# A change to a kernel

A Trainium2 kernel in Tile for eight cores. Each change is traced through the code before it is run; then its result is given, and at the end why.

## The inputs

From the reference program:

~~~python
kernel_name = 'mk_prb_d1_jaxref_r4_e6328b'
~~~

The reference program's inputs, by name, type and shape, before any split over the cores:

~~~text
L0_attn_x: bfloat16 [2, 2048, 256]
L0_attn_W_in: bfloat16 [256, 1024]
L0_attn_conv_w: bfloat16 [4, 1, 512]
L0_attn_conv_b: bfloat16 [512]
L0_attn_W_x: bfloat16 [512, 96]
L0_attn_W_dt: bfloat16 [64, 512]
L0_attn_b_dt: bfloat16 [512]
L0_attn_A_log: bfloat16 [512, 16]
L0_attn_D: bfloat16 [512]
L0_attn_W_out: bfloat16 [512, 256]
L0_ffn_gate_w: bfloat16 [15, 256]
L0_ffn_fc1_w: bfloat16 [15, 512, 256]
L0_ffn_fc1_b: bfloat16 [15, 512]
L0_ffn_geglu_mult: bfloat16 [15, 256]
L0_ffn_fc2_w: bfloat16 [15, 256, 256]
L0_ffn_fc2_b: bfloat16 [15, 256]
L0_ffn_s_fc1_w: bfloat16 [1024, 256]
L0_ffn_s_fc1_b: bfloat16 [1024]
L0_ffn_s_geglu_mult: bfloat16 [512]
L0_ffn_s_fc2_w: bfloat16 [256, 512]
L0_ffn_s_fc2_b: bfloat16 [256]
~~~

## The kernel

This version passes the check below.

~~~python
from contextlib import ExitStack
import numpy as np
import concourse.bass as bass
from concourse import mybir
BF = mybir.dt.bfloat16
F32 = mybir.dt.float32
ACT = mybir.ActivationFunctionType
ALU = mybir.AluOpType
ENG = mybir.EngineType
GROUPS = [list(range(8))]
ALL8 = ("core_a", "core_b", "hbm")
E = 15
NS = 16
def input_shard_spec():
    return {
        "L0_attn_A_log": (("core_b", "hbm"), None),
        "L0_ffn_fc1_w": (None, ("core_b", "hbm"), None),
        "L0_ffn_fc2_w": (None, ("core_b", "hbm"), None),
        "L0_ffn_s_fc1_w": (ALL8, None),
        "L0_ffn_s_fc2_w": (ALL8, None),
    }
def kernel(tc, ins, outs):
    nc = tc.nc
    with ExitStack() as ctx:
        ctx.enter_context(tc.manual_schedule(engines={ENG.PE, ENG.Activation, ENG.DVE, ENG.Pool, ENG.SP}))
        body(tc, nc, ins, outs, ctx)
def body(tc, nc, ins, outs, ctx):
    x = ins["L0_attn_x"]
    out = outs[0]
    const = ctx.enter_context(tc.sbuf_pool(name="const", bufs=1))
    dram = ctx.enter_context(tc.tile_pool(name="dram", bufs=1, space=bass.MemoryType.DRAM))
    accp = ctx.enter_context(tc.psum_pool(name="accp", bufs=1))
    psp = ctx.enter_context(tc.psum_pool(name="psp", bufs=4))
    yps = ctx.enter_context(tc.psum_pool(name="yps", bufs=2))
    ffp = ctx.enter_context(tc.sbuf_pool(name="ffp", bufs=3))
    cbp = ctx.enter_context(tc.sbuf_pool(name="cbp", bufs=4))
    ectx = ExitStack()
    early_pool = ectx.enter_context(tc.sbuf_pool(name="early_pool", bufs=1, side="right"))
    fctx = ExitStack()
    front = fctx.enter_context(tc.sbuf_pool(name="front", bufs=1))
    def ps(shape, dt, name):
        return psp.tile(shape, dt, name=name, tag="ps")
    def ps2(shape, dt, name):
        return yps.tile(shape, dt, name=name, tag="py")
    win = front.tile([128, 2, 512], BF, name="win")
    win2 = const.tile([128, 2, 512], BF, name="win2")
    s1r = front.tile([128, 256], BF, name="s1r")
    s2r = front.tile([32, 512], BF, name="s2r")
    gw = front.tile([15, 256], BF, name="gw")
    wx = front.tile([128, 4, 96], BF, name="wx")
    nc.sync.dma_start(out=s1r[:], in_=ins["L0_ffn_s_fc1_w"][:, :])
    nc.scalar.dma_start(out=gw[:], in_=ins["L0_ffn_gate_w"][:, :])
    ident = const.tile([128, 128], BF, name="ident")
    nc.gpsimd.memset(ident[:], 0.0)
    nc.gpsimd.affine_select(out=ident[:], in_=ident[:], compare_op=ALU.not_equal, fill=1.0,
                            base=0, pattern=[[-1, 128]], channel_multiplier=1)
    v1 = front.tile([56, 128], BF, name="v1")
    nc.gpsimd.dma_start(out=v1[0:16, :], in_=ins["L0_attn_conv_w"].rearrange("k o (m p) -> (k o m) p", p=128))
    nc.gpsimd.dma_start(out=v1[16:20, :], in_=ins["L0_attn_conv_b"].rearrange("(m p) -> m p", p=128))
    pid = nc.partition_id()
    q = pid % 4
    b = pid // 4
    xt = const.tile([128, 4, 256], BF, name="xt")
    xv = x.rearrange("b (c q p) d -> q b c p d", c=4, q=4)
    nc.sync.dma_start(out=xt[:], in_=xv[bass.ds(q, 1), bass.ds(b, 1)].rearrange("q b c p d -> p (q b c) d"))
    xh = front.tile([12, 256], BF, name="xh")
    xrows = x.rearrange("b t d -> (b t) d")
    r0 = b * 2048 + q * 128
    for c in range(4):
        rr = bass.ds((r0 + 4093) % 4096, 3) if c == 0 else bass.ds(r0 + (c * 512 - 3), 3)
        (nc.scalar if c < 2 else nc.gpsimd).dma_start(out=xh[3 * c:3 * c + 3, :], in_=xrows[rr, :])
    tab = np.ones((8, 12, 1), np.float32)
    tab[0, 0:3] = 0.0
    tab[4, 0:3] = 0.0
    masks = nc.inline_tensor(tab, name="halo_masks")
    hm = front.tile([12, 1], F32, name="hm")
    nc.scalar.dma_start(out=hm[:], in_=masks[bass.ds(pid, 1)].rearrange("a p o -> (a p) o"))
    nc.gpsimd.dma_start(out=v1[40:56, :], in_=ins["L0_ffn_geglu_mult"][bass.ds(b * 7, 8)].rearrange("e (m p) -> (e m) p", p=128))
    nc.gpsimd.dma_start(out=v1[20:24, :], in_=ins["L0_attn_b_dt"].rearrange("(m p) -> m p", p=128))
    nc.gpsimd.dma_start(out=v1[24:28, :], in_=ins["L0_attn_D"].rearrange("(m p) -> m p", p=128))
    nc.gpsimd.dma_start(out=v1[28:36, :], in_=ins["L0_ffn_s_fc1_b"].rearrange("(m p) -> m p", p=128))
    nc.gpsimd.dma_start(out=v1[36:40, :], in_=ins["L0_ffn_s_geglu_mult"].rearrange("(m p) -> m p", p=128))
    fc1r = front.tile([128, 8, 256], BF, name="fc1r")
    fc2r = front.tile([128, 4, 256], BF, name="fc2r")
    f1 = ins["L0_ffn_fc1_w"]
    f2 = ins["L0_ffn_fc2_w"]
    def load_half(hf):
        nc.sync.dma_start(out=fc1r[:, 4 * hf:4 * hf + 4, :], in_=f1[bass.ds(b * 7 + 4 * hf, 4)].rearrange("e r d -> r e d"))
        nc.sync.dma_start(out=fc2r[:, 2 * hf:2 * hf + 2, :],
                          in_=f2[bass.ds(b * 7 + 4 * hf, 4)].rearrange("e d f -> (e d) f").rearrange("(i p) f -> p i f", p=128))
    winv = ins["L0_attn_W_in"].rearrange("(k p) n -> p k n", p=128)
    nc.sync.dma_start(out=win[:], in_=winv[:, :, 0:512])
    nc.sync.dma_start(out=s2r[:], in_=ins["L0_ffn_s_fc2_w"][:, :])
    load_half(0)
    nc.sync.dma_start(out=wx[:], in_=ins["L0_attn_W_x"].rearrange("(m p) n -> p m n", p=128))
    wdt = front.tile([64, 512], BF, name="wdt")
    nc.sync.dma_start(out=wdt[:], in_=ins["L0_attn_W_dt"][:, :])
    alog = front.tile([128, NS], BF, name="alog")
    nc.sync.dma_start(out=alog[:], in_=ins["L0_attn_A_log"][:, :])
    v2 = front.tile([60, 128], BF, name="v2")
    nc.sync.dma_start(out=v2[:], in_=ins["L0_ffn_fc1_b"].rearrange("e (m p) -> (e m) p", p=128))
    wout = const.tile([128, 4, 256], BF, name="wout")
    nc.sync.dma_start(out=wout[:], in_=ins["L0_attn_W_out"].rearrange("(m p) n -> p m n", p=128))
    load_half(1)
    nc.sync.dma_start(out=win2[:], in_=winv[:, :, 512:1024])
    b2 = const.tile([16, 256], BF, name="b2")
    nc.sync.dma_start(out=b2[0:15, :], in_=ins["L0_ffn_fc2_b"][:, :])
    nc.sync.dma_start(out=b2[15:16, :], in_=ins["L0_ffn_s_fc2_b"].rearrange("(o n) -> o n", o=1))
    st = front.tile([128, 5, 6], F32, name="st")
    mv = front.tile([128, 5, 2], F32, name="mv")
    rstd = front.tile([128, 4], F32, name="rstd")
    rsth = front.tile([12, 1], F32, name="rsth")
    xn = front.tile([128, 4, 256], BF, name="xn")
    xnh = front.tile([12, 256], BF, name="xnh")
    comb = const.tile([128, 4, 16], BF, name="comb")
    nc.vector.memset(comb[:, :, 15:16], 1.0)
    for c in range(4):
        nc.vector.bn_stats(out=st[:, c, :], in_=xt[:, c, :])
    for c in range(4):
        nc.vector.bn_aggr(out=mv[:, c, :], in_=st[:, c, :])
    nc.vector.tensor_scalar(out=rstd[:], in0=mv[:, 0:4, 1], scalar1=1e-5, scalar2=None, op0=ALU.add)
    nc.scalar.activation(out=rstd[:], in_=rstd[:], func=ACT.Sqrt)
    nc.vector.bn_stats(out=st[0:12, 4, :], in_=xh[:])
    nc.vector.reciprocal(out=rstd[:], in_=rstd[:])
    for c in range(4):
        nc.vector.tensor_scalar(out=xn[:, c, :], in0=xt[:, c, :], scalar1=mv[:, c, 0:1], scalar2=rstd[:, c:c + 1],
                                op0=ALU.subtract, op1=ALU.mult)
        if c == 0:
            nc.vector.bn_aggr(out=mv[0:12, 4, :], in_=st[0:12, 4, :])
        elif c == 1:
            nc.vector.tensor_scalar(out=rsth[:], in0=mv[0:12, 4, 1:2], scalar1=1e-5, scalar2=None, op0=ALU.add)
            nc.scalar.activation(out=rsth[:], in_=rsth[:], func=ACT.Sqrt)
    nc.vector.reciprocal(out=rsth[:], in_=rsth[:])
    nc.vector.tensor_tensor(out=rsth[:], in0=rsth[:], in1=hm[:], op=ALU.mult)
    nc.vector.tensor_scalar(out=xnh[:], in0=xh[:], scalar1=mv[0:12, 4, 0:1], scalar2=rsth[:],
                            op0=ALU.subtract, op1=ALU.mult)
    stage = [const.tile([128, 1152 if i == 0 else 768], BF, name="stage%d" % i) for i in range(4)]
    wag = [const.tile([128, 8, 1152 if i == 0 else 768], BF, name="wag%d" % i) for i in range(4)]
    vt = const.tile([128, 56], F32, name="vt")
    mult = vt[:, 40:56].rearrange("p (e k) -> p k e", k=2)
    pss = ps([128, 384], BF, "pss")
    for k in range(2):
        nc.tensor.transpose(pss[:, k * 128:(k + 1) * 128], s1r[:, k * 128:(k + 1) * 128], ident[:])
    pg = ps2([128, 2, 16], BF, "pg")
    for k in range(2):
        nc.tensor.transpose(pg[:, k, 0:15], gw[:, k * 128:(k + 1) * 128], ident[0:15, 0:15])
    gT = front.tile([128, 2, 15], BF, name="gT")
    nc.scalar.copy(out=gT[:], in_=pg[:, :, 0:15])
    def piece_transposes(i):
        pp = (ps if i == 0 else ps2)([128, 768], BF, "pp")
        for k in range(2):
            for e in range(2):
                o = (k * 2 + e) * 128
                nc.tensor.transpose(pp[:, o:o + 128], fc1r[:, 2 * i + e, k * 128:(k + 1) * 128], ident[:])
        for k in range(2):
            nc.tensor.transpose(pp[:, 512 + k * 128:640 + k * 128], fc2r[:, i, k * 128:(k + 1) * 128], ident[:])
        return pp
    def piece_store(i, pp):
        off = 384 if i == 0 else 0
        if i == 0:
            nc.scalar.copy(out=stage[i][:, off:off + 512], in_=pp[:, 0:512])
        else:
            nc.vector.tensor_copy(out=stage[i][:, off:off + 512], in_=pp[:, 0:512])
        nc.vector.tensor_tensor(out=stage[i][:, off + 512:off + 768].rearrange("p (k e f) -> p k e f", k=2, e=2),
                                in0=pp[:, 512:768].rearrange("p (k e f) -> p k e f", k=2, e=2),
                                in1=mult[:, :, 2 * i:2 * i + 2].unsqueeze(3).to_broadcast([128, 2, 2, 64]), op=ALU.mult)
    xnT = const.tile([128, 2, 4, 131], BF, name="xnT")
    pt = ps([128, 2, 4, 128], BF, "pt")
    for c in range(4):
        for k in range(2):
            nc.tensor.transpose(pt[:, k, c, :], xn[:, c, k * 128:(k + 1) * 128], ident[:])
    ph = ps2([128, 2, 4, 3], BF, "ph")
    for k in range(2):
        nc.tensor.transpose(ph[:, k, :, :].rearrange("p c t -> p (c t)"), xnh[:, k * 128:(k + 1) * 128], ident[0:12, 0:12])
    pv1 = ps2([128, 56], BF, "pv1")
    nc.tensor.transpose(pv1[:], v1[:], ident[0:56, 0:56])
    nc.scalar.copy(out=xnT[:, 1, :, 3:131], in_=pt[:, 1])
    nc.vector.tensor_copy(out=xnT[:, 0, :, 3:131], in_=pt[:, 0])
    nc.vector.tensor_copy(out=xnT[:, :, :, 0:3], in_=ph[:])
    nc.vector.tensor_copy(out=vt[:], in_=pv1[:])
    diag = front.tile([128, 16, 128], BF, name="diag")
    xs = front.tile([128, 4, 4, 131], BF, name="xs")
    u = const.tile([128, 4, 512], BF, name="u")
    sres = const.tile([128, 4, 512], BF, name="sres")
    ex0 = front.tile([128, 1, 2, 4, 2, 128], BF, name="ex0")
    ex1 = early_pool.tile([128, 3, 2, 4, 2, 128], BF, name="ex1")
    for m in range(4):
        for k in range(4):
            i = k * 4 + m
            (nc.vector if m == 0 else nc.gpsimd).tensor_scalar(out=diag[:, i, :], in0=ident[:], scalar1=vt[:, i:i + 1],
                                                              scalar2=None, op0=ALU.mult)
    plg = ps2([128, 4, 16], F32, "plg")
    for m in range(4):
        for hh in range(2):
            pi = ps([128, 2, 131], F32, "pi")
            for k in range(2):
                nc.tensor.matmul(pi[:], win[:, k, m * 128:(m + 1) * 128], xnT[:, k, 2 * hh:2 * hh + 2, :],
                                 start=(k == 0), stop=(k == 1))
            if hh == 0:
                nc.scalar.copy(out=xs[:, m, 0:2, :], in_=pi[:])
            else:
                nc.vector.tensor_copy(out=xs[:, m, 2:4, :], in_=pi[:])
        if m == 0:
            for k in range(4):
                nc.tensor.transpose(pss[:, 256 + k * 32:288 + k * 32], s2r[:, k * 128:(k + 1) * 128], ident[0:32, 0:32])
            nc.scalar.copy(out=stage[0][:, 0:256], in_=pss[:, 0:256])
            nc.vector.tensor_tensor(out=stage[0][:, 256:384].rearrange("p (k f) -> p k f", k=4),
                                    in0=pss[:, 256:384].rearrange("p (k f) -> p k f", k=4),
                                    in1=vt[:, 36:40].unsqueeze(2).to_broadcast([128, 4, 32]), op=ALU.mult)
    pp0 = piece_transposes(0)
    piece_store(0, pp0)
    for c in range(4):
        for k in range(2):
            nc.tensor.matmul(plg[:, c, 0:15], xnT[:, k, c, 3:131], gT[:, k, :], start=(k == 0), stop=(k == 1))
    cc0 = tc.collective(replica_groups=GROUPS, shared_outs=[wag[0][:]], sems=1)
    with cc0 as cc:
        inc = cc.remote_dma_broadcast_einops(wag[0][:], stage[0][:], remote_sem=cc.sems[0], repeat="R p f -> S p R f")
        cc.wait_inc(cc.sems[0], inc, acquire=[wag[0][:]])
    bcd = dram.tile([32, 4, 8, 128], BF, name="bcd")
    cbd = dram.tile([16, 512], BF, name="cbd")
    rx1 = dram.tile([128, 3, 8, 2, 128], BF, name="rx1")
    yrd = [dram.tile([128, 8, 128], BF, name="yrd%d" % c) for c in range(3)]
    rx0 = const.tile([128, 8, 2, 128], BF, name="rx0")
    yr3 = const.tile([128, 8, 128], BF, name="yr3")
    og = const.tile([128, 8, 256], BF, name="og")
    blocks = ExitStack()
    state = {}
    def open_block(n, shared):
        blocks.close()
        state["cc"] = blocks.enter_context(tc.collective(replica_groups=GROUPS, sems=n, shared_outs=shared))
        state["ids"] = iter(range(n))
    open_block(9, [bcd[:], rx0[:], rx1[:]] + [t[:] for t in wag[1:]] + [t[:] for t in yrd])
    def send(dst, src, **pattern):
        cc = state["cc"]
        sem = cc.sems[next(state["ids"])]
        inc = cc.remote_dma_broadcast_einops(dst, src, remote_sem=sem, **pattern)
        cc.wait_inc(sem, inc, acquire=[dst])
    def send_weights(i):
        send(wag[i][:], stage[i][:], repeat="R p f -> S p R f")
    lg = const.tile([128, 4, 15], F32, name="lg")
    t8 = const.tile([128, 4, 8], F32, name="t8")
    nm = const.tile([128, 4], F32, name="nm")
    el = const.tile([128, 4, 15], F32, name="el")
    se = const.tile([128, 4], F32, name="se")
    den = const.tile([128, 4], F32, name="den")
    combf = const.tile([128, 4, 15], F32, name="combf")
    negA = const.tile([128, NS], F32, name="negA")
    px = ps2([96, 512], F32, "px")
    for m in range(4):
        pc = ps([128, 4, 128], F32, "pc")
        for k in range(4):
            nc.tensor.matmul(pc[:], diag[:, k * 4 + m, :], xs[:, m, :, k:k + 128], start=(k == 0), stop=(k == 3))
        nc.scalar.activation(out=u[:, m, :], in_=pc[:].rearrange("p c t -> p (c t)"), func=ACT.Silu, bias=vt[:, 16 + m:17 + m])
        if m >= 2:
            nc.tensor.matmul(px[:], wx[:, m - 2, :], u[:, m - 2, :], start=(m == 2), stop=False)
    for m in range(2, 4):
        nc.tensor.matmul(px[:], wx[:, m, :], u[:, m, :], start=False, stop=(m == 3))
    nc.vector.tensor_copy(out=lg[:], in_=plg[:, :, 0:15])
    for c in range(4):
        nc.vector.max(out=t8[:, c, :], in_=lg[:, c, :])
    nc.vector.tensor_scalar(out=nm[:], in0=t8[:, :, 0], scalar1=-1.0, scalar2=None, op0=ALU.mult)
    xdbl = front.tile([96, 512], BF, name="xdbl")
    nc.vector.tensor_copy(out=xdbl[0:64], in_=px[0:64])
    nc.vector.tensor_copy(out=xdbl[64:96], in_=px[64:96])
    send(bcd[:], xdbl[64:96, :].rearrange("n (c i) -> n c i", c=4), repeat="R n c i -> S n c R i")
    pp1 = piece_transposes(1)
    piece_store(1, pp1)
    pds = []
    for m in range(4):
        pd = ps([128, 512], F32, "pd")
        nc.tensor.matmul(pd[:], wdt[:, m * 128:(m + 1) * 128], xdbl[0:64, :], start=True, stop=True)
        pds.append(pd)
    for lo, hi in ((0, 1), (1, 4)):
        for m in range(4):
            nc.scalar.activation(out=(ex1 if lo else ex0)[:, :, 0, m, 0, :], in_=pds[m][:, lo * 128:hi * 128].rearrange("p (c i) -> p c i", i=128),
                                 func=ACT.Softplus, bias=vt[:, 20 + m:21 + m])
    uv = u[:].rearrange("p m (c i) -> p c m i", c=4)
    def finish_ex(c):
        e = ex0[:, 0] if c == 0 else ex1[:, c - 1]
        nc.vector.tensor_tensor(out=e[:, 0, :, 1, :], in0=e[:, 0, :, 0, :], in1=uv[:, c], op=ALU.mult)
        nc.vector.tensor_copy(out=e[:, 1], in_=e[:, 0])
    finish_ex(0)
    send(rx0[:], ex0[:, 0].rearrange("p b m a i -> p (b m) a i"), rearrange="R p S a i -> S p R a i")
    pp2 = piece_transposes(2)
    piece_store(2, pp2)
    for c in range(1, 4):
        finish_ex(c)
    pp3 = piece_transposes(3)
    piece_store(3, pp3)
    pv2 = ps2([128, 60], BF, "pv2")
    nc.tensor.transpose(pv2[:], v2[:], ident[0:60, 0:60])
    fb = const.tile([128, 60], F32, name="fb")
    nc.vector.tensor_copy(out=fb[:], in_=pv2[:])
    wod = const.tile([128, 4, 256], BF, name="wod")
    for m in range(4):
        nc.gpsimd.tensor_scalar(out=wod[:, m, :], in0=wout[:, m, :], scalar1=vt[:, 24 + m:25 + m], scalar2=None, op0=ALU.mult)
    nc.scalar.activation(out=negA[:], in_=alog[:], func=ACT.Exp)
    nc.vector.tensor_scalar(out=negA[:], in0=negA[:], scalar1=-1.0, scalar2=None, op0=ALU.mult)
    for c in range(4):
        nc.scalar.activation(out=el[:, c, :], in_=lg[:, c, :], func=ACT.Exp, bias=nm[:, c:c + 1], accum_out=se[:, c:c + 1])
    acc = accp.tile([128, 4, 256], F32, name="acc")
    def routing():
        for c in range(4):
            nc.vector.scalar_tensor_tensor(out=combf[:, c, :], in0=lg[:, c, :], scalar=t8[:, c, 2:3], in1=el[:, c, :],
                                           op0=ALU.is_ge, op1=ALU.mult, accum_out=den[:, c:c + 1])
        nc.vector.scalar_tensor_tensor(out=den[:], in0=se[:], scalar=1e-20, in1=den[:], op0=ALU.mult, op1=ALU.add)
        nc.vector.reciprocal(out=den[:], in_=den[:])
        nc.vector.tensor_tensor(out=comb[:, :, 0:15], in0=combf[:], in1=den[:].unsqueeze(2).to_broadcast([128, 4, 15]), op=ALU.mult)
        pcb = ps2([16, 4, 128], BF, "pcb")
        for c in range(4):
            nc.tensor.transpose(pcb[:, c, :], comb[:, c, :], ident[:])
        cbT = const.tile([16, 512], BF, name="cbT")
        nc.vector.tensor_copy(out=cbT[:], in_=pcb[:].rearrange("e c t -> e (c t)"))
        nc.gpsimd.dma_start(out=cbd[:], in_=cbT[:])
        for c in range(4):
            nc.tensor.matmul(acc[:, c, :], cbT[:, c * 128:(c + 1) * 128], b2[:], start=(c % 2 == 0), stop=False, skip_group_check=True)
    def wslot(e):
        hf, i = (0, e) if e < 7 else (1, e - 7)
        return wag[i // 2], (384 if i < 2 else 0), hf, i % 2
    def w1(e, mm, k):
        t, off, hf, i = wslot(e)
        o = off + (k * 2 + i) * 128
        return t[:, hf * 4 + mm, o:o + 128]
    def w2(e, k):
        t, off, hf, i = wslot(e)
        o = off + 512 + (k * 2 + i) * 64
        return t[:, hf * 4:hf * 4 + 4, o:o + 64]
    class Unit:
        def __init__(self, lw1, lw2, bias, e):
            self.lw1, self.lw2, self.bias, self.e = lw1, lw2, bias, e
        def load(self):
            if self.e is not None:
                self.cb = cbp.tile([128, 512], BF, name="cb")
                nc.sync.dma_start(out=self.cb[:], in_=cbd[self.e:self.e + 1, :].to_broadcast([128, 512]))
        def fc1(self):
            pool = ffp if self.i < 2 else ffp2
            self.gl = pool.tile([128, 2, 512], BF, name="gl", bufs=2 if self.i < 2 else 7)
            self.xh = pool.tile([128, 2, 512], BF, name="fxh", bufs=2 if self.i < 2 else 4)
            for part, dst, func in ((2, self.gl, ACT.Gelu), (0, self.xh, ACT.Identity)):
                for j in range(2):
                    p = ps([128, 4, 128], F32, "pf")
                    for k in range(2):
                        nc.tensor.matmul(p[:], self.lw1(part + j, k), xnT[:, k, :, 3:131], start=(k == 0), stop=(k == 1))
                    nc.scalar.activation(out=dst[:, j, :], in_=p[:].rearrange("p c t -> p (c t)"), func=func, bias=self.bias(part + j))
        def mul(self):
            nc.vector.tensor_tensor(out=self.gl[:], in0=self.gl[:], in1=self.xh[:], op=ALU.mult)
        def weigh(self):
            if self.e is not None:
                eng = nc.vector if self.last else nc.gpsimd
                eng.tensor_tensor(out=self.gl[:], in0=self.gl[:], in1=self.cb[:].unsqueeze(1).to_broadcast([128, 2, 512]), op=ALU.mult)
        def fc2(self):
            nr = 8 if self.e is None else 4
            for c in range(4):
                for j in range(2):
                    nc.tensor.matmul(acc[:, c, :].rearrange("p (r d) -> p r d", r=nr), self.gl[:, j, c * 128:(c + 1) * 128],
                                     self.lw2(j), start=False, stop=False, skip_group_check=True)
    units = []
    for s in range(2):
        units.append(Unit(lambda mm, k, s=s: wag[0][:, (mm // 2) * 4 + 2 * s + mm % 2, k * 128:(k + 1) * 128],
                          lambda k, s=s: wag[0][:, :, 256 + (2 * s + k) * 32:256 + (2 * s + k) * 32 + 32],
                          lambda mm, s=s: vt[:, 28 + (mm // 2) * 4 + 2 * s + mm % 2:29 + (mm // 2) * 4 + 2 * s + mm % 2], None))
    for e in (0, 1, 7, 8, 2, 3, 9, 10, 4, 5, 11, 12, 6, 13, 14):
        units.append(Unit(lambda mm, k, e=e: w1(e, mm, k), lambda k, e=e: w2(e, k),
                          lambda mm, e=e: fb[:, e * 4 + mm:e * 4 + mm + 1], e))
    fctx.close()
    bcp = ctx.enter_context(tc.sbuf_pool(name="bcp", bufs=3, reuse_waits="tile"))
    scp = ctx.enter_context(tc.sbuf_pool(name="scp", bufs=4, reuse_waits="tile"))
    dap = ctx.enter_context(tc.sbuf_pool(name="dap", bufs=4, reuse_waits="tile"))
    dlp = ctx.enter_context(tc.sbuf_pool(name="dlp", bufs=2, reuse_waits="tile"))
    hlast = const.tile([128, NS], BF, name="hlast")
    b4 = b * 4
    S = 16
    bcs = {}
    dls = {}
    das = {}
    hs = {}
    pys = {}
    def load_bc(s):
        c, g = s // 4, s % 4
        bb = bcp.tile([128, 4, 512], BF, name="bb")
        cm = bcp.tile([128, 4, 512], BF, name="cm")
        for t, o in ((bb, 0), (cm, 16)):
            nc.sync.dma_start(out=t[:].rearrange("p n (r i) -> p n r i", r=4),
                              in_=bcd[o + 4 * g:o + 4 * g + 4, c, bass.ds(b4, 4), :].unsqueeze(0).to_broadcast([128, 4, 4, 128]))
        bcs[s] = (bb, cm)
    def pick(c):
        dl = dlp.tile([128, 512], BF, name="dl")
        du = dlp.tile([128, 512], BF, name="du")
        for a, t in ((0, dl), (1, du)):
            tv = t[:].rearrange("p (r i) -> p r i", r=4)
            if c == 0:
                nc.vector.tensor_copy(out=tv, in_=rx0[:, bass.ds(b4, 4), a, :])
            else:
                nc.sync.dma_start(out=tv, in_=rx1[:, c - 1, bass.ds(b4, 4), a, :])
        dls[c] = (dl, du)
    def exps(s):
        c, g = s // 4, s % 4
        da = dap.tile([128, 4, 512], F32, name="da")
        for i in range(4):
            n = 4 * g + i
            nc.scalar.activation(out=da[:, i, :], in_=dls[c][0][:], func=ACT.Exp, scale=negA[:, n:n + 1])
        das[s] = da
    def binput(s):
        bb = bcs[s][0]
        nc.vector.tensor_tensor(out=bb[:], in0=bb[:], in1=dls[s // 4][1][:].unsqueeze(1).to_broadcast([128, 4, 512]), op=ALU.mult)
    def scan(s):
        c, g = s // 4, s % 4
        bb = bcs[s][0]
        h = scp.tile([128, 4, 512], BF, name="h")
        hs[s] = h
        for i in range(4):
            n = 4 * g + i
            nc.vector.tensor_tensor_scan(out=h[:, i, :], data0=das[s][:, i, :], data1=bb[:, i, :],
                                         initial=0.0 if c == 0 else hlast[:, n:n + 1], op0=ALU.mult, op1=ALU.add)
            if i == 1 and s + 1 < S:
                binput(s + 1)
            if s == S - 1 and i == 1:
                obs_send()
    def hsave(s):
        c, g = s // 4, s % 4
        if c < 3:
            nc.vector.tensor_copy(out=hlast[:, 4 * g:4 * g + 4], in_=hs[s][:, :, 511])
    def hc(s):
        h, cm = hs[s], bcs[s][1]
        if s < S - 1:
            nc.gpsimd.tensor_tensor(out=h[:], in0=h[:], in1=cm[:], op=ALU.mult)
        else:
            nc.gpsimd.tensor_tensor(out=h[:, 0:2], in0=h[:, 0:2], in1=cm[:, 0:2], op=ALU.mult)
            nc.vector.tensor_tensor(out=h[:, 2:4], in0=h[:, 2:4], in1=cm[:, 2:4], op=ALU.mult)
    def ysum(s):
        c, g = s // 4, s % 4
        if g == 0:
            pys[c] = ps2([128, 512], F32, "py")
        for i in range(4):
            nc.tensor.matmul(pys[c][:], ident[:], hs[s][:, i, :], start=(g == 0 and i == 0), stop=(g == 3 and i == 3))
    def yexchange(c):
        ys = dlp.tile([128, 2, 4, 128], BF, name="ys", bufs=1)
        pv = pys[c][:].rearrange("p (r i) -> p r i", r=4)
        nc.scalar.copy(out=ys[:, 0], in_=pv)
        if c == 3:
            nc.vector.tensor_copy(out=ys[:, 1], in_=pv)
        else:
            nc.scalar.copy(out=ys[:, 1], in_=pv)
        send((yr3 if c == 3 else yrd[c])[:], ys[:].rearrange("p d r i -> p (d r) i"), rearrange="R p S i -> S p R i")
    def ygate(c):
        yg = dlp.tile([128, 4, 128], BF, name="yg", bufs=1)
        if c == 3:
            src = yr3[:, bass.ds(b4, 4), :]
        else:
            nc.sync.dma_start(out=yg[:], in_=yrd[c][:, bass.ds(b4, 4), :])
            src = yg[:]
        nc.vector.tensor_tensor(out=yg[:], in0=src, in1=sres[:, :, c * 128:(c + 1) * 128], op=ALU.mult)
        for m in range(4):
            nc.tensor.matmul(acc[:, c, :], yg[:, m, :], wout[:, m, :], start=False, stop=(m == 3), skip_group_check=True)
    outv = out.rearrange("b (c q p) d -> c p b q d", c=4, q=4)
    def obs_send():
        obs = dlp.tile([128, 3, 256], BF, name="obs", bufs=1)
        nc.vector.tensor_tensor(out=obs[:], in0=acc[:, 0:3, :], in1=xt[:, 0:3, :], op=ALU.add)
        send(wag[1][:], obs[:].rearrange("p c f -> p (c f)"), repeat="R p f -> S p R f")
        for c in range(3):
            for bb_ in range(2):
                nc.sync.dma_start(out=outv[c, :, bb_], in_=wag[1][:, 4 * bb_:4 * bb_ + 4, c * 256:(c + 1) * 256])
    def residual_gate():
        for m in range(4):
            pr = ps([128, 4, 128], F32, "pr")
            for k in range(2):
                nc.tensor.matmul(pr[:], win2[:, k, m * 128:(m + 1) * 128], xnT[:, k, :, 3:131], start=(k == 0), stop=(k == 1))
            nc.scalar.activation(out=sres[:, m, :], in_=pr[:].rearrange("p c t -> p (c t)"), func=ACT.Silu)
    def skip_path():
        nc.vector.tensor_tensor(out=u[:], in0=u[:], in1=sres[:], op=ALU.mult)
        for c in range(4):
            for m in range(4):
                nc.tensor.matmul(acc[:, c, :], u[:, m, c * 128:(c + 1) * 128], wod[:, m, :], start=False, stop=False, skip_group_check=True)
    for i, un in enumerate(units):
        un.last = i >= 14
        un.i = i
    fc1_at = {0: [0, 1], 2: [2, 3], 4: [4, 5], 5: [6, 7], 7: [8, 9], 8: [10, 11], 10: [12, 13], 11: [14], 12: [15, 16]}
    exp_at = {1: [2, 3, 4], 3: [5, 6, 7], 6: [8, 9, 10], 9: [11, 12, 13], 12: [14, 15]}
    load_bc(0)
    load_bc(1)
    load_bc(2)
    pick(0)
    binput(0)
    exps(0)
    exps(1)
    def merge(i):
        units[i].mul()
        units[i].weigh()
    early = {13: [16]}
    late = {1: [0, 1], 4: [2, 3], 6: [4, 5], 7: [6, 7], 9: [8, 9, 10], 10: [11], 11: [12], 12: [13, 14, 15]}
    for s in range(S):
        for i in early.get(s, ()):
            merge(i)
        scan(s)
        hsave(s)
        hc(s)
        for i in fc1_at.get(s, ()):
            units[i].load()
            units[i].fc1()
        for i in late.get(s - 1, []) + early.get(s - 1, []):
            units[i].fc2()
        if s == 0:
            routing()
        if s:
            ysum(s - 1)
        if s in (6, 9, 12):
            yexchange(s // 3 - 2)
        if s == 0:
            send(rx1[:], ex1[:].rearrange("p c b m a i -> p c (b m) a i"), rearrange="R p c S a i -> S p c R a i")
            ectx.close()
            ffp2 = ctx.enter_context(tc.sbuf_pool(name="ffp2", bufs=1, side="right", reuse_waits="tile"))
        if s == 1:
            pick(1)
        for t in exp_at.get(s, ()):
            exps(t)
        if s == 1:
            residual_gate()
        for i in late.get(s, ()):
            merge(i)
        if s == 5:
            skip_path()
        if s in (9, 12, 14):
            ygate({9: 0, 12: 1, 14: 2}[s])
        if s == 13:
            open_block(3, [wag[1][:], og[:], yr3[:]])
        if s in (3, 7):
            pick((s + 1) // 4 + 1)
        if s in (2, 4, 6):
            send_weights(s // 2)
        if s + 3 < S:
            load_bc(s + 3)
    ysum(S - 1)
    yexchange(3)
    ygate(3)
    ob = dlp.tile([128, 256], BF, name="ob", bufs=1)
    nc.vector.tensor_tensor(out=ob[:], in0=acc[:, 3, :], in1=xt[:, 3, :], op=ALU.add)
    send(og[:], ob[:], repeat="R p f -> S p R f")
    for bb_ in range(2):
        nc.scalar.dma_start(out=outv[3, :, bb_], in_=og[:, 4 * bb_:4 * bb_ + 4, :])
    blocks.close()
~~~

## The check

Each version is built for the chip and then run in the instruction-level simulator with its race detector on. The run must end, and the outputs must be finite and agree with the reference within bounds. A version can fail by a data race, a semaphore race, a deadlock, NaN or inf, wrong values, a read of memory that it has not written, or a refusal by the build. The simulator fills memory that was never written with NaN and refuses most reads of bytes that still belong to an earlier tile. Tile gives a tile its slot at its first write; tiles of one tag take their slots in the order in which the code first writes them, while other ready work may be reordered; a deadlock over slots is found when the kernel is built. The race detector takes semaphore waits and drains, with what follows from them, as order. Queue order serves between TensorE's matmuls and transposes, except in the row-tile case below; on another engine it does not order a compute instruction's write after an earlier compute instruction's read, whatever the distance. It also counts as data races, when nothing orders them, two engines on one PSUM bank and 32-partition quadrant, reads included; two matmuls from different row tiles of one tiling mode into one bank and quadrant; and two Pool instructions in which different Q7 cores both read or both write the same 16 partitions, the cores being counted from each operand's start partition. A wait on an engine's compute instruction covers its earlier compute instructions. Most reads of SBUF or PSUM bytes last written under another tensor's name are refused, padding included.

## Change 1, to the kernel above

~~~diff
--- before.py
+++ after.py
@@ -222,7 +222,7 @@
     yrd = [dram.tile([128, 8, 128], BF, name="yrd%d" % c) for c in range(3)]
     rx0 = const.tile([128, 8, 2, 128], BF, name="rx0")
     yr3 = const.tile([128, 8, 128], BF, name="yr3")
-    og = const.tile([128, 8, 256], BF, name="og")
+    og = rx0[:].rearrange("p r a i -> p r (a i)")
     blocks = ExitStack()
     state = {}
     def open_block(n, shared):
@@ -333,9 +333,9 @@
                 self.cb = cbp.tile([128, 512], BF, name="cb")
                 nc.sync.dma_start(out=self.cb[:], in_=cbd[self.e:self.e + 1, :].to_broadcast([128, 512]))
         def fc1(self):
-            pool = ffp if self.i < 2 else ffp2
-            self.gl = pool.tile([128, 2, 512], BF, name="gl", bufs=2 if self.i < 2 else 7)
-            self.xh = pool.tile([128, 2, 512], BF, name="fxh", bufs=2 if self.i < 2 else 4)
+            self.gl = (ffp.tile([128, 2, 512], BF, name="gl", bufs=2) if self.i % 7 < 2
+                       else ffp2.tile([128, 2, 512], BF, name="gl", bufs=5))
+            self.xh = (ffp if self.i % 4 < 2 else ffp2).tile([128, 2, 512], BF, name="fxh", bufs=2)
             for part, dst, func in ((2, self.gl, ACT.Gelu), (0, self.xh, ACT.Identity)):
                 for j in range(2):
                     p = ps([128, 4, 128], F32, "pf")
@@ -365,9 +365,14 @@
     fctx.close()
     bcp = ctx.enter_context(tc.sbuf_pool(name="bcp", bufs=3, reuse_waits="tile"))
     scp = ctx.enter_context(tc.sbuf_pool(name="scp", bufs=4, reuse_waits="tile"))
-    dap = ctx.enter_context(tc.sbuf_pool(name="dap", bufs=4, reuse_waits="tile"))
+    dap = ctx.enter_context(tc.sbuf_pool(name="dap", bufs=1, reuse_waits="tile"))
     dlp = ctx.enter_context(tc.sbuf_pool(name="dlp", bufs=2, reuse_waits="tile"))
-    hlast = const.tile([128, NS], BF, name="hlast")
+    ND = 5
+    dabuf = [dap.tile([128, 4, 512], F32, name="da%d" % i) for i in range(ND)]
+    for t in dabuf:
+        nc.gpsimd.memset(t[:, :, 0:1], 0.0)
+    hin = const.tile([128, NS], BF, name="hin")
+    d0 = [None] + [const.tile([128, NS], F32, name="d0_%d" % i) for i in range(1, 4)]
     b4 = b * 4
     S = 16
     bcs = {}
@@ -395,10 +400,13 @@
         dls[c] = (dl, du)
     def exps(s):
         c, g = s // 4, s % 4
-        da = dap.tile([128, 4, 512], F32, name="da")
+        da = dabuf[s % ND]
+        if g == 0 and c:
+            nc.gpsimd.tensor_tensor(out=d0[c][:], in0=negA[:], in1=dls[c][0][:, 0:1].to_broadcast([128, NS]), op=ALU.mult)
+            nc.scalar.activation(out=d0[c][:], in_=d0[c][:], func=ACT.Exp)
         for i in range(4):
             n = 4 * g + i
-            nc.scalar.activation(out=da[:, i, :], in_=dls[c][0][:], func=ACT.Exp, scale=negA[:, n:n + 1])
+            nc.scalar.activation(out=da[:, i, 1:512], in_=dls[c][0][:, 1:512], func=ACT.Exp, scale=negA[:, n:n + 1])
         das[s] = da
     def binput(s):
         bb = bcs[s][0]
@@ -408,18 +416,28 @@
         bb = bcs[s][0]
         h = scp.tile([128, 4, 512], BF, name="h")
         hs[s] = h
-        for i in range(4):
-            n = 4 * g + i
-            nc.vector.tensor_tensor_scan(out=h[:, i, :], data0=das[s][:, i, :], data1=bb[:, i, :],
-                                         initial=0.0 if c == 0 else hlast[:, n:n + 1], op0=ALU.mult, op1=ALU.add)
-            if i == 1 and s + 1 < S:
-                binput(s + 1)
-            if s == S - 1 and i == 1:
-                obs_send()
+        da = das[s]
+        if s in (0, S - 1):
+            for i in range(4):
+                nc.vector.tensor_tensor_scan(out=h[:, i, :], data0=da[:, i, :], data1=bb[:, i, :],
+                                             initial=0.0, op0=ALU.mult, op1=ALU.add)
+                if s == S - 1 and i == 1:
+                    obs_send()
+                if s == 0 and i == 1:
+                    binput(1)
+        else:
+            nc.vector.tensor_tensor_scan(out=h[:].rearrange("p n t -> p (n t)"), data0=da[:].rearrange("p n t -> p (n t)"),
+                                         data1=bb[:].rearrange("p n t -> p (n t)"), initial=0.0, op0=ALU.mult, op1=ALU.add)
+        if s + 1 < S and s + 1 >= 4:
+            n = 4 * ((s + 1) % 4)
+            nb = bcs[s + 1][0]
+            nc.vector.tensor_tensor(out=nb[:, :, 0], in0=nb[:, :, 0], in1=hin[:, n:n + 4], op=ALU.add)
     def hsave(s):
         c, g = s // 4, s % 4
         if c < 3:
-            nc.vector.tensor_copy(out=hlast[:, 4 * g:4 * g + 4], in_=hs[s][:, :, 511])
+            nc.vector.tensor_tensor(out=hin[:, 4 * g:4 * g + 4], in0=hs[s][:, :, 511], in1=d0[c + 1][:, 4 * g:4 * g + 4], op=ALU.mult)
+        if s + 2 < S:
+            binput(s + 2)
     def hc(s):
         h, cm = hs[s], bcs[s][1]
         if s < S - 1:
@@ -474,8 +492,8 @@
     for i, un in enumerate(units):
         un.last = i >= 14
         un.i = i
-    fc1_at = {0: [0, 1], 2: [2, 3], 4: [4, 5], 5: [6, 7], 7: [8, 9], 8: [10, 11], 10: [12, 13], 11: [14], 12: [15, 16]}
-    exp_at = {1: [2, 3, 4], 3: [5, 6, 7], 6: [8, 9, 10], 9: [11, 12, 13], 12: [14, 15]}
+    fc1_at = {0: [0, 1], 2: [2, 3], 3: [4, 5], 4: [6], 5: [7], 6: [8, 9], 7: [10], 8: [11], 9: [12], 10: [13, 14], 11: [15], 12: [16]}
+    exp_at = {1: [2, 3, 4, 5], 4: [6, 7, 8, 9], 8: [10, 11, 12, 13], 12: [14, 15]}
     load_bc(0)
     load_bc(1)
     load_bc(2)
@@ -486,8 +504,8 @@
     def merge(i):
         units[i].mul()
         units[i].weigh()
-    early = {13: [16]}
-    late = {1: [0, 1], 4: [2, 3], 6: [4, 5], 7: [6, 7], 9: [8, 9, 10], 10: [11], 11: [12], 12: [13, 14, 15]}
+    early = {}
+    late = {1: [0, 1], 3: [2, 3], 4: [4], 5: [5, 6], 7: [7, 8], 8: [9], 9: [10, 11], 11: [12, 13], 12: [14], 13: [15, 16]}
     for s in range(S):
         for i in early.get(s, ()):
             merge(i)
@@ -522,7 +540,7 @@
         if s in (9, 12, 14):
             ygate({9: 0, 12: 1, 14: 2}[s])
         if s == 13:
-            open_block(3, [wag[1][:], og[:], yr3[:]])
+            open_block(3, [wag[1][:], rx0[:], yr3[:]])
         if s in (3, 7):
             pick((s + 1) // 4 + 1)
         if s in (2, 4, 6):
@@ -534,7 +552,7 @@
     ygate(3)
     ob = dlp.tile([128, 256], BF, name="ob", bufs=1)
     nc.vector.tensor_tensor(out=ob[:], in0=acc[:, 3, :], in1=xt[:, 3, :], op=ALU.add)
-    send(og[:], ob[:], repeat="R p f -> S p R f")
+    send(og, ob[:], repeat="R p f -> S p R f")
     for bb_ in range(2):
         nc.scalar.dma_start(out=outv[3, :, bb_], in_=og[:, 4 * bb_:4 * bb_ + 4, :])
     blocks.close()
~~~

### Trace

1. The diff, hunk by hunk.
 - `og` becomes a view of `rx0` (128 x 8 x 256 BF), and its own tile of 4096 bytes per partition goes.
 - `fc1`: `gl` takes 2 slots in `ffp` when `i % 7 < 2`, else 5 in `ffp2`. `fxh` takes 2 in `ffp` when `i % 4 < 2`, else 2 in `ffp2`.
 - `da` becomes five fixed tiles `dabuf`, with column 0 of each 512-run set to 0 by Pool. `hlast` goes; `hin` and `d0[1..3]` come.
 - `exps` writes columns 1 to 511, and for `g == 0 and c` it writes `d0[c]` (Pool multiply, ACT Exp).
 - `scan` runs one flat scan of 2048, with separate ones at s = 0 and 15; `hin` is added to column 0 of the next `bb`. `hsave` multiplies by `d0[c + 1]` and calls `binput(s + 2)`.
 - New tables `fc1_at`, `exp_at`, `early`, `late`; the second block shares `rx0[:]`; the last send takes `og`.

2. `og` over `rx0`. Is `rx0` still needed when peers write it? Its readers are the two `tensor_copy` in `pick(0)`, before the loop. The remote write comes after `open_block(3, [wag[1][:], rx0[:], yr3[:]])` at s = 13, which closes the old block and shares the tensor again, as `wag[1]` does after its weight reads. The shape is 8 x (2 x 128) = 8 x 256, the same as before, and the bytes keep the name `rx0`. What the collective does on entry lies outside the printed lines; nothing printed speaks against the view.

3. Slots of `gl`. In `ffp` the units are 0, 1, 7, 8, 14, 15. Unit 7 (s = 5) needs unit 0's `fc2`: `late[1]`, so s = 2. Unit 14 (s = 10) needs unit 7: `late[7]`, `fc2` at s = 8. Unit 15 (s = 11) needs unit 8, the same. In `ffp2` the units are 2 to 6, then 9 to 13, then 16. Unit 9 (s = 6) needs 2 (`fc2` at s = 4); 12 (s = 9) needs 5 (s = 6); 16 (s = 12) needs 9 (`late[8]`, s = 9). Each holder is released by code written earlier.

4. Slots of `fxh` and `cb`. `ffp`: 4 (s = 3) after 0 (`mul` at s = 1), 9 (s = 6) after 5 (s = 5), 13 (s = 10) after 9 (s = 8), 16 (s = 12) after 12 (s = 11). `ffp2`: 6 after 2, 11 (s = 8) after 7 (s = 7), 15 (s = 11) after 11 (s = 9). `cb` with 4 slots: 11 (s = 8) after 7 (s = 7), 16 (s = 12) after 12 (s = 11). No slot cycle appears. `ffp2` exists from the end of s = 0, and its first use is unit 2 at s = 2.

5. Weights. Unit 6 (e = 2, `wag[1]`) runs `fc1` at s = 4, its send being at s = 2. Unit 10 (`wag[2]`) runs at s = 7, sent at s = 4. Unit 14 (`wag[3]`) runs at s = 10, sent at s = 6. `fc2` of units 15 and 16 stands at s = 14, before `obs_send` at s = 15. These hold.

6. `dabuf` reuse. Does any `exps(t)` come before `scan(t - 5)`? At s = 1, `exps(5)` writes buffer 0 after `scan(0)`. At s = 4, `exps(9)` writes buffer 4 after `scan(4)` of the same trip. At s = 8, `exps(13)` writes buffer 3 after `scan(8)`. At s = 12, `exps(15)` writes buffer 0 after `scan(10)`. Every scan has its `exps` before it: 6 at s = 4, 10 at s = 8, 14 at s = 12. Column 0 is written only by the memset and stays 0.

7. Flat scan arithmetic. With da = 0 at column 0 the state becomes `bb[:, n, 0]`, so each of the four runs restarts. For c > 0 the carried part is `h[511] * exp(A * dl[0])`, added into column 0. `hin[:, 0:4]` from `hsave(0)` is consumed in `scan(3)`, and `hsave(4)` overwrites it later. `binput(4)` runs in `hsave(2)`, before that add. The algebra is right if `d0` holds its values in time.

8. Who writes `d0[1]` before its first read? The reader is in `hsave`: `in1=d0[c + 1][:, 4 * g:4 * g + 4]`, under `if c < 3`. At s = 0, c = 0 and g = 0, so it reads `d0[1][:, 0:4]`. The only writers are in `exps`, under `if g == 0 and c:`, so `d0[1]` is written by `exps(4)` alone.
 The calls of `exps` in code order: `exps(0)` and `exps(1)` before the loop (c = 0, no write), `exp_at` has no entry 0, and `exp_at[1]` is `[2, 3, 4, 5]`. So `exps(4)` is issued in trip s = 1.

9. Order within a trip: `scan(s)`, `hsave(s)`, `hc(s)` come first; `for t in exp_at.get(s, ()): exps(t)` stands far below. Thus `hsave(0)` and `hsave(1)` both precede the write of `d0[1]`. Could a later hunk move `hsave`? None does; the loop head is changed nowhere. Could the dependency run the other way? A read written before the write makes the later write wait for the read; it does not make the read wait.
 The other chunks repeat it: `hsave(4)` reads `d0[2]` at s = 4, while `exps(8)` comes later in the same trip; `hsave(8)` reads `d0[3]` while `exps(12)` comes later at s = 8.

10. Does anything else initialise `d0`? The tiles come from `const.tile([128, NS], F32, ...)`, and the memset loop covers `dabuf` only. So the DVE multiply at s = 0 takes 16 bytes per partition that no instruction has written. With NaN fill, `hin` and then `bb` of step 4 would be spoiled too, but the read itself comes first.

11. Space. Left side: `dap` grows by 8192 bytes, `og` frees 4096, and the new small tiles take a few hundred bytes. Right side: `ffp2` falls from 11 tiles to 7 of 2048 bytes, 8192 less. The sum after the front closes does not grow.

12. Operands. The `d0` multiply on Pool has only SBUF inputs, and Exp runs in place on ACT. No legality fault is seen.

13. Weighing. The slot tables, buffer rotation and `rx0` view hold up on the printed lines. The read of `d0[1]` in `hsave(0)` before `exps(4)` is certain on every schedule, on every core, at the first trip. The forecast is a failure by a read of never-written memory; a NaN report, or a refusal at build because the tile has no first write yet, is the less likely naming of the same fault.

Verdict before the run: it reads memory that it has not written, or goes out of bounds (chance of passing: 3 in 100).

### Result

The version read memory that it had not written, or went out of bounds.

~~~text
concourse.bass_interp.WorkerFailure: Worker process crashed during simulation: 2 (exit code 1), 3 (exit code 1), 4 (exit code 1), 5 (exit code 1), 6 (exit code 1), 7 (exit code 1), 8 (exit code 1)
Worker 2 raised RuntimeError: Attempt to read data for sbuf tensor d0_1_480 (id: 67) accessed memory that's uninitialized
(The other workers' errors are in this exception's `raised`, and on stderr.)
~~~

## Trying a fix

Steps 8 to 10 found this: sbuf tensor d0_1_480 (id 67), refused on worker 2, is `d0[1]`, read by `hsave(0)`. The repair keeps the raw state in `hin` and multiplies just before the column-0 add, where all three `d0` tiles are already written.

~~~diff
--- before.py
+++ after.py
@@ -432,9 +432,10 @@
             n = 4 * ((s + 1) % 4)
             nb = bcs[s + 1][0]
+            nc.vector.tensor_tensor(out=hin[:, n:n + 4], in0=hin[:, n:n + 4], in1=d0[(s + 1) // 4][:, n:n + 4], op=ALU.mult)
             nc.vector.tensor_tensor(out=nb[:, :, 0], in0=nb[:, :, 0], in1=hin[:, n:n + 4], op=ALU.add)
     def hsave(s):
         c, g = s // 4, s % 4
         if c < 3:
-            nc.vector.tensor_tensor(out=hin[:, 4 * g:4 * g + 4], in0=hs[s][:, :, 511], in1=d0[c + 1][:, 4 * g:4 * g + 4], op=ALU.mult)
+            nc.vector.tensor_copy(out=hin[:, 4 * g:4 * g + 4], in_=hs[s][:, :, 511])
         if s + 2 < S:
             binput(s + 2)
~~~

The first readers of `d0[1]`, `d0[2]` and `d0[3]` become `scan(3)`, `scan(7)` and `scan(11)`, after their writers in trips 1, 4 and 8. Each slice of `hin` is multiplied once before `hsave` rewrites it, and the state is already BF, so the product keeps its rounding. No space is added. Left are faults the early stop hid: the `rx0` view in the second block, and the BF carry against the bounds. Chance of passing: 82 in 100.

The patched version passed the check.

The run confirms that the patch cures the fault, with the slot tables, rotation and `rx0` view kept; no hunk was tested alone, and the patched version was not run on a chip. It gives up the fused save: twelve multiplies become twelve copies and twelve multiplies on DVE. The try's "where all three `d0` tiles are already written" is false until trip 8: at `scan(3)` only `d0[1]` is written, and at `scan(7)` `d0[3]` is not. Each multiply needs only the tile of its own chunk, and that one is written.

## Why change 1 failed

The check's statement gives the rule: a version can fail by a read of memory that it has not written. A write issued later can only wait for such a read; it cannot serve it. Before the change no such factor existed: `hsave` filled `hlast` in one chunk, `scan` read it four steps later, and chunk 0 took `initial=0.0`.

The message names the tile, `d0_1`, and no instruction. By the code, only the reads in `hsave(0)` and `hsave(1)` come before its write in `exps(4)`, and the one in `hsave(0)` is first on the same engine. On a chip, by the code, the carry into steps 4, 5, 8 and 12 would be multiplied by whatever SBUF held (not run).

The trace in hindsight. The forecast was right, and by the real cause. Steps 8 and 9 decided it, by setting the trips of the `exps` calls against the place of `hsave` in the loop; step 10 ruled out any other initialiser. Step 2 left open what the collective does on entry with `rx0`. The failing run does not settle that, but the patched version keeps `og` over `rx0`, the slot tables and the `dabuf` rotation unchanged and passes, so those doubts are closed for this check. Step 13's "on every core" agrees with the code; the message prints only worker 2's error.

To carry over. When a change makes a per-chunk factor in one helper and consumes it in another, list the loop trip and the place in the trip of each first write and first read, since a write issued later, in the same trip or in a later one, does not serve an earlier read.
